# A change to a kernel

A Trainium2 kernel in raw Bass. Each change is traced through the code before it is run; then its result is given, and at the end why.

## The inputs

The reference program's inputs, by name, type and shape:

~~~text
x: float32 [8, 384, 32, 32]
L0_conv_ln_w: float32 [384]
L0_conv_ln_b: float32 [384]
L0_conv_in_proj_w: float32 [1536, 384]
L0_conv_conv_w: float32 [768, 3]
L0_conv_conv_b: float32 [768]
L0_conv_x_proj_w: float32 [56, 768]
L0_conv_dt_proj_w: float32 [768, 24]
L0_conv_dt_proj_b: float32 [768]
L0_conv_A_log: float32 [768, 16]
L0_conv_D: float32 [768]
L0_conv_out_proj_w: float32 [384, 768]
L0_conv_mlp_w1: float32 [1536, 384]
L0_conv_mlp_b1: float32 [1536]
L0_conv_mlp_w2: float32 [384, 1536]
L0_conv_mlp_b2: float32 [384]
L1_conv_gate_w: float32 [384, 4]
L1_conv_gate_b: float32 [4]
L1_conv_w1: float32 [4, 384, 384]
L1_conv_b1: float32 [4, 384]
L1_conv_w2: float32 [4, 384, 384]
L1_conv_b2: float32 [4, 384]
~~~

## The kernel

This version passes the check below. Parts that the changes do not touch are left out, as marked.

~~~python
from contextlib import ExitStack
from itertools import islice
import numpy as np
import concourse.bass as bass
from concourse import mybir
F32 = mybir.dt.float32
F32R = mybir.dt.float32r
ALU = mybir.AluOpType
ACT = mybir.ActivationFunctionType
AX = mybir.AxisListType
P = 128
NB, C, L = 8, 384, 1024
T = 512
HALVES = L // T
NU = NB * HALVES
# ... lines 16 to 18 left out
E, KTOP = 4, 2
KC, KD, KH = C // P, DI // P, HID // P
CH = T // P
G3 = 3
# ... lines 23 to 25 left out
GN_CH = C // 32
NBB = 3
BIAS = (0, 4, KD, 2 * KD)
BIAS_AFTER = {("MU", 0): 0, ("VAR", 0): 1, ("XM", KD - 1): 2}
HH = KH // 2
NDA = 2
NHT = 2
# ... lines 33 to 38 left out
ORDER = ("Y3 Y4 pad:3:0:0 Y5 pad:5:3:11 DT3 GN0 pad:5:19:8 O0 DT4 DT5 O1 O2 MU0 M1.0 M1.1 M1.2 "
         "M1.3 pad:1:6:1 VAR0 M1.4 pad:0:7:3 M1.5 pad:1:0:0 pad:2:4:2 XM0 XM1 XM2 M2.0 pad:3:6:0 "
         "XM3 M2.1 pad:0:9:5 XM4 XM5 M2.2 Z0 Z1 XP0 Z2 M1.6 pad:0:3:0 M1.7 M1.8 M1.9 M1.10 M1.11 "
         "pad:3:14:0 Y0 Y1 pad:3:4:0 M2.3 DT0 M2.4 DT1 pad:0:5:0 Y2 M2.5 DT2 Z3 Z4 CT0 Z5")
LAGS = {"Y.dve": 1, "Y.pool": 2, "Z.act": 4, "O.act": 1, "M1.act": 0, "M2.dve": 1, "MU.dve": 1,
        "MU.act": 3, "VAR.act": 1, "VAR.pool": 6, "XM.act": 0, "XM.pool": 2, "XM.act2": 2,
        "XP.act": 11, "XP.sync": 2, "CT.dve": 7, "DT.act": 1, "DT.pool": 6, "GN.act": 2,
# ... lines 46 to 79 left out
class Event:
# ... lines 81 to 85 left out
    def inc_by(self, instruction):
        instruction.then_inc(self.sem, self.step)
    def wait(self, eng, unit, i=None, back=0):
        i = self.per_unit - 1 if i is None else i
        if isinstance(unit.n, int) and unit.n < back:
            return
        eng.wait_ge(self.sem, unit.n * (self.per_unit * self.step)
                    + (self.base + (i + 1 - back * self.per_unit) * self.step))
# ... lines 94 to 116 left out
class Experts:
    def __init__(self, a, big, vv):
# ... lines 119 to 125 left out
        at = 0
        views = {}
        for name, width in (("group", KC * C), ("ones", P), ("b1", E * KC), ("b2", KC * E),
                            ("gate_w", KC * E), ("gate_b", E)):
            views[name] = flat(vv)[:, at:at + width]
            at += width
        self.spare = flat(vv)[:, at:]
# ... lines 133 to 150 left out
class Gate:
    def __init__(self, consts, st1, eps):
# ... lines 153 to 161 left out
        self.lg, self.off = take("a b", NT, E), take("a b", NB, E)
# ... lines 163 to 165 left out
    def stats(self, images, bank, dve=None, act=None, pe=None, dv=None, ac=None, pc=None, only=None,
              meanwhile=None):
        group_stats(dve, act, pe, dv, ac, pc, self.mv[:, :, images, :], self.consts.group, bank,
                    self.tmp[:, :, images], self.gn[:, :, images, :], self.eps, "gn1", only=only,
                    meanwhile=meanwhile)
# ... lines 171 to 190 left out
    def offset_dve(self, eng, dv, images, bank):
        nb = images.stop - images.start
        dv.add(eng.tensor_tensor(
            self.off[:, images, :], self.consts.gate_b[:, None, :].to_broadcast([P, nb, E]),
            bank[:, 0:nb * E].rearrange("p (b e) -> p b e", b=nb), ALU.subtract), "off")
# ... lines 196 to 203 left out
    def logits_dve(self, eng, n, bank):
        b = n // HALVES
        src = bank.rearrange("p (c e) -> p c e", c=CH)[:, :, 0:E]
        return eng.tensor_tensor(
            self.lg[:, n * CH:(n + 1) * CH, :], src,
            self.off[:, b:b + 1, :].to_broadcast([P, CH, E]), ALU.add)
class Chain:
    def __init__(self, sem):
        self.sem, self.n, self.at = sem, 0, {}
    def add(self, instruction, mark=None):
        instruction.then_inc(self.sem, 1)
        self.n += 1
        if mark is not None:
            self.at[mark] = self.n
    def own(self, eng):
        eng.wait_ge(self.sem, self.n)
def shared_groups(m):
    first, last = m * P // GN_CH * GN_CH, ((m + 1) * P - 1) // GN_CH * GN_CH + GN_CH - 1
    return range(first // P, last // P + 1)
def group_stats(dve, act, pe, dv, ac, pc, mv, group, bank, tmp, gn, eps, tag, affine=False,
                only=None, meanwhile=None):
# ... lines 225 to 227 left out
    if pe is not None:
        for src, dst, mark in ((mv[:, :, :, 0], mean_ps, "mean"), (tmp, var_ps, "var")):
            if only not in (None, mark):
                continue
            pe.wait_ge(*dv[tag + (" mv" if mark == "mean" else " sq")])
# ... lines 233 to 238 left out
    if dve is not None:
# ... lines 240 to 247 left out
        if meanwhile:
            meanwhile()
# ... lines 250 to 257 left out
    if act is not None:
        act.wait_ge(pc[0], pc[1] + 2)
        if affine:
            act.activation(gn[:, :, :, 1], var_ps, ACT.Ln, bias=eps[:, 0:1]).then_inc(ac[0], 1)
# ... lines 262 to 264 left out
        else:
            act.activation(gn[:, :, :, 1], var_ps, ACT.Sqrt, bias=eps[:, 0:1]).then_inc(ac[0], 1)
def layer0(nc, a, sem, psum, ident, st1, gn0, eps, x_d, x1_d, b_d, big, vv, consts, gate):
    with ExitStack() as ctx:
# ... lines 269 to 276 left out
        dt_b = sb("dt_b", [P, KD])
# ... lines 278 to 284 left out
        xn = sb("xn", [P, 2, KC, T])
# ... lines 286 to 315 left out
        small = [(conv_w, "conv_w"), (conv_b, "conv_b"), (dt_b, "dt_b"), (d_sk, "D"),
# ... lines 317 to 324 left out
        with nc.Block() as block:
            @block.vector
            def _(eng):
# ... lines 328 to 331 left out
                for h in range(HALVES):
                    eng.wait_ge(s_xs[h], 16)
                    for k in range(KC):
                        dv.add(eng.bn_stats(st0[:, k, 0, h, :], xn[:, h, k, :]))
# ... lines 336 to 344 left out
            marks = {k: (dv.sem, v) for k, v in dv.at.items()}
            @block.sync
            def _(eng):
                for h in range(HALVES):
                    eng.dma_start(xn[:, h, :, :], x_d[0, :, :, h * T:(h + 1) * T])\
# ... lines 350 to 359 left out
            def _(eng):
                eng.preload_act_table_set("natural_log_exp_and_others")
# ... lines 362 to 407 left out
        e_dp, e_sp = ev("dt_proj", KD), ev("softplus", 4 * KD)
        e_dt, e_w = ev("dt", KD), ev("dt_x", KD)
        freed = {"Y": ("post", lambda i: (e_yz, i)), "Z": ("mid", lambda i: (e_sz, i)),
                 "GN": ("pre", lambda i: None),
                 "O": ("post", lambda i: (e_t, i)), "M1": ("post", lambda i: (e_ge, i)),
                 "M2": ("post", lambda i: (e_x1, i)), "MU": ("pre", lambda i: (e_ce, KC - 1)),
                 "VAR": ("pre", lambda i: (e_rs, 0)), "XM": ("pre", lambda i: (e_xe, i)),
                 "XP": ("pre", lambda i: (e_db, 0)), "CT": ("pre", lambda i: (e_cc, 0)),
                 "DT": ("pre", lambda i: (e_sp, 4 * i + 1))}
        def entry(word):
# ... lines 418 to 422 left out
            if (name, int(i)) in (("Y", 0), ("Y", 1), ("Y", 2), ("DT", 3), ("DT", 4), ("DT", 5)):
# ... lines 424 to 430 left out
        def bank(name, i):
            return dense[place[(name, i)] % NDB]
        s_stat, s_rpe, s_ract = sem("stat_done"), sem("gn_rest_pe"), sem("gn_rest_act")
        s_rpool = sem("gn_rest_pool")
        in_first = [next(q for q, s in enumerate(order) if q % NDB == r and s[0] != "post")
                    for r in range(NDB)]
        rest_pos = max(in_first)
        assert rest_pos > place[("MU", 0)]
# ... lines 439 to 441 left out
        def bank_free(eng, units, name, i):
# ... lines 443 to 447 left out
            if same:
                kind, _, _, (event, at) = same[-1]
                event.wait(eng, units[kind], at)
                return
            for kind, ahead in (("post", -1), ("mid", 0), ("pre", 1)):
                same = [s for q, s in enumerate(order) if q % NDB == pos % NDB and s[0] == kind]
                n = units["step"] - 1 + ahead
                if same and 0 <= n < NU:
                    event, at = same[-1][3]
                    event.wait(eng, Unit(n // HALVES, n % HALVES), at)
# ... lines 458 to 473 left out
        def scan_pool(eng, u, k):
# ... lines 475 to 499 left out
            first = vv[:, k % 2, :, 0]
            e_v.inc_by(eng.tensor_tensor(first, first, hl[:, n, js], ALU.add))
# ... lines 502 to 525 left out
        def last_act(eng, u, k):
            g, n = scan_of(k)
            scanned(eng, u, G3 * k + G3 - 1)
            eng.activation(hl[:, n, G3 * g:G3 * g + G3], hh[:, k % 2, :, T - 1],
                           ACT.Copy).then_inc(s_hl, 1)
        def wait_last(eng, u, k):
            eng.wait_ge(s_hl, u.b * SLOTS + (k + 1))
        def scan_dve(eng, u, k, i):
# ... lines 534 to 537 left out
            elif i == 0 or (u.n == 0 and k == 0):
                e_v.wait(eng, u, k)
            if i == 0:
# ... lines 541 to 546 left out
                elif not u.half and k >= 2:
# ... lines 548 to 554 left out
        def spread_act(eng, u, k, c):
# ... lines 556 to 560 left out
            elif before >= NYS:
# ... lines 562 to 565 left out
            e_sc.inc_by(eng.activation(yq[:, g, :] if n == FIRST else ys[:, before % NYS, :],
                                       ht[c % NHT][:, 0:G3 * P], ACT.Copy,
# ... lines 568 to 589 left out
        def init_act(eng, u, k, c):
# ... lines 591 to 595 left out
            e_in.inc_by(eng.activation(y_part(g, c), ht[c % NHT][:, 0:G3 * P], ACT.Copy,
                                       scale=ct[:, u.half, c, n:n + 1]))
        def scan_pe(eng, u, k, c):
            at = CH * k + c - NHT
            back, last = (0, (at // CH, at % CH)) if at >= 0 else (1, (SLOTS - 1, CH + at))
            if last in INITS:
                e_in.wait(eng, u, INITS.index(last), back=back)
            elif spread(*last):
# ... lines 604 to 612 left out
        def exp_table(eng):
            eng.preload_act_table_set("natural_log_exp_and_others")
# ... lines 615 to 617 left out
        def stream_sync(eng, u, q):
# ... lines 619 to 621 left out
            elif r < 3:
# ... lines 623 to 626 left out
        def stages_of(units):
# ... lines 628 to 660 left out
            def z_stage(j):
                def pe(eng):
                    bank_free(eng, units, "Z", j)
                    for k in range(KC):
                        ins = eng.matmul(bank("Z", j)[:, :], w_in[:, k, DI + j * P:DI + (j + 1) * P],
                                         xn[:, w.half, k, :], start=(k == 0), stop=(k == KC - 1))
# ... lines 667 to 669 left out
                def act(eng):
                    for q in batch(j, ZB):
                        e_gt.wait(eng, w, q, back=1)
                        e_zp.wait(eng, w, q)
                        e_sz.inc_by(eng.activation(sz[:, q, :], bank("Z", q)[:, :], ACT.Silu,
                                                   bias=b_in[:, KD + q:KD + q + 1]))
# ... lines 676 to 678 left out
            def o_stage(m):
                def pe(eng):
                    if m == 0 and u.n == 0:
                        eng.wait_ge(s_wout, 16)
                    bank_free(eng, units, "O", m)
                    for k in range(KD):
                        if m == 0:
                            e_gt.wait(eng, u, k)
                        ins = eng.matmul(bank("O", m)[:, :], w_out[:, k, m * P:(m + 1) * P],
# ... lines 688 to 691 left out
                def act(eng):
# ... lines 693 to 695 left out
                    e_t.inc_by(eng.activation(tt[:, m, :], bank("O", m)[:, :], ACT.Copy))
                st[("O", m)] = (6, {"pe": (0, pe), "act": (lag("O", m, "act"), act)})
            def m1_stage(m):
                q = m // 2 + (3 if m >= HH else 0)
                def pe(eng):
                    bank_free(eng, units, "M1", m)
# ... lines 702 to 706 left out
                    for k in range(KC):
                        ins = eng.matmul(bank("M1", m)[:, :], w[:, m % 2, k, :], tt[:, k, :],
# ... lines 709 to 712 left out
                def act(eng):
                    for i in batch(m, MB):
# ... lines 715 to 721 left out
                        e_ge.inc_by(eng.activation(hid[:, i % HH, :], bank("M1", i)[:, :], ACT.Gelu,
                                                   bias=b1[:, i:i + 1]))
                    exp_table(eng)
                st[("M1", m)] = (3, {"pe": (0, pe)} | ({"act": (lag("M1", m, "act"), act)} if batch(m, MB) else {}))
# ... lines 726 to 757 left out
            def load_x():
                def sync(eng):
# ... lines 760 to 764 left out
                    e_xin.inc_by(eng.dma_start(xn[:, v.half, :, :], x_half(x_d, v)))
                def act(eng):
                    if v.n == HALVES:
                        eng.wait_ge(s_rpool, 4)
                    e_gb.inc_by(eng.activation(
                        gnb[:, v.half, :, :], gn0[:, :, v.ds(), :].rearrange("p k o s -> p (k o) s"),
                        ACT.Copy))
                    e_gb.wait(eng, v)
                    e_xin.wait(eng, v)
                    for k in range(KC):
                        e_gn.inc_by(eng.activation(
                            xn[:, v.half, k, :], xn[:, v.half, k, :], ACT.Identity,
                            bias=gnb[:, v.half, k, 0:1], scale=gnb[:, v.half, k, 1:2]))
                return sync, act
            def mu_stage():
                def pe(eng):
                    bank_free(eng, units, "MU", 0)
                    e_gn.wait(eng, v)
                    for k in range(KC):
                        ins = eng.matmul(bank("MU", 0)[:, :], mean_w, xn[:, v.half, k, :],
# ... lines 785 to 787 left out
                def dve(eng):
                    e_mu.wait(eng, v)
                    for k in range(KC):
                        e_ce.inc_by(eng.tensor_tensor(xn[:, v.half, k, :], xn[:, v.half, k, :],
                                                      bank("MU", 0)[:, :], ALU.subtract))
                        yield
                def act(eng):
                    e_m2.wait(eng, v, back=3)
                    for k in range(KC):
                        e_ce.wait(eng, v, k)
                        e_sq.inc_by(eng.activation(hid[:, KC + k, :], xn[:, v.half, k, :],
                                                   ACT.Square))
                st[("MU", 0)] = (3, {"pe": (0, pe), "dve": (lag("MU", 0, "dve"), dve),
                                     "act": (lag("MU", 0, "act"), act)})
            def var_stage():
# ... lines 803 to 810 left out
                def act(eng):
                    e_xh.wait(eng, v, back=1)
                    e_var.wait(eng, v)
                    e_rs.inc_by(eng.activation(rstd[:, :], bank("VAR", 0)[:, :], ACT.Ln,
                                               bias=eps[:, 0:1]))
                    e_rs.wait(eng, v, 0)
                    e_rs.inc_by(eng.activation(rstd[:, :], rstd[:, :], ACT.Exp, scale=-0.5))
                def pool(eng):
                    e_rs.wait(eng, v)
                    for k in range(KC):
                        e_xh.inc_by(eng.tensor_tensor(xn[:, v.half, k, :], xn[:, v.half, k, :],
# ... lines 822 to 824 left out
            def xm_stage(j):
                def pe(eng):
# ... lines 827 to 830 left out
                    for k in range(KC):
                        ins = eng.matmul(bank("XM", j)[:, :], w_in[:, k, j * P:(j + 1) * P],
                                         xn[:, v.half, k, :], start=(k == 0), stop=(k == KC - 1))
# ... lines 834 to 836 left out
                def act(eng):
                    if j == 0 and v.n == 0:
                        eng.wait_ge(s_bias, 2)
# ... lines 840 to 846 left out
                    ps, w, c = bank("XM", j), conv_w[:, j, :], conv_c[:, j, :]
                    if v.n == 0:
                        eng.activation(xm[:, j % 2, 0, :], ps[:, :], ACT.Identity,
                                       bias=b_in[:, j:j + 1])
                        e_xe.inc_by(eng.activation(xc[:, 0, j, :], ps[:, :], ACT.Identity,
                                                   scale=w[:, 2:3], bias=c[:, 2:3]))
                        return
                    if not v.half:
                        eng.activation(halo[:, j, 0:2], ps[:, T - 2:T], ACT.Identity,
                                       scale=w[:, 0:1], bias=c[:, 0:1])
                        eng.activation(halo[:, j, 2:3], ps[:, T - 1:T], ACT.Identity,
                                       scale=w[:, 1:2], bias=c[:, 1:2])
                    for tap in range(2):
                        eng.activation(xm[:, j % 2, tap, :], ps[:, :], ACT.Identity,
                                       scale=w[:, tap:tap + 1], bias=c[:, tap:tap + 1])
                    e_xe.inc_by(eng.activation(xc[:, v.half, j, :], ps[:, :], ACT.Identity,
                                               scale=w[:, 2:3], bias=c[:, 2:3]))
# ... lines 864 to 888 left out
                def silu(eng):
                    for i in batch(j, XB if v.n else KD):
                        e_cv.wait(eng, v, 2 * i + 1)
                        y = xc[:, v.half, i, :]
                        e_xc.inc_by(eng.activation(y, y, ACT.Silu, bias=conv_b[:, i:i + 1]))
# ... lines 894 to 898 left out
            def xp_stage():
# ... lines 900 to 910 left out
                def act(eng):
# ... lines 912 to 915 left out
                    e_db.inc_by(eng.activation(dbc[0:NX, :], bank("XP", 0)[0:NX, :], ACT.Copy))
# ... lines 917 to 929 left out
                    yield 0.5
                def dve(eng):
                    e_ct.wait(eng, v)
                    c_t = bank("CT", 0)[:, :].rearrange("p (c r) -> p c r", c=CH)
                    e_cc.inc_by(eng.tensor_copy(ct[:, v.half, :, :], c_t[:, :, RANK + NS:NX]))
                st[("CT", 0)] = (0.5, {"pe": (0, pe), "dve": (lag("CT", 0, "dve"), dve)})
            def dt_stage(v, j):
                group = G3 * NS * (j // G3 + 1)
                def pe(eng):
                    bank_free(eng, units, "DT", j)
                    if j == 0:
                        e_db.wait(eng, v)
                    e_dp.inc_by(eng.matmul(bank("DT", j)[:, :], w_dt[:, j * P:(j + 1) * P],
# ... lines 943 to 948 stand in the diff
                    e_w.wait(eng, v, j, back=1)
                    if j < 3:
                        e_dt.wait(eng, v, KD - 3 + j, back=1)
                    else:
                        e_dt.wait(eng, v, j - 3)
# ... lines 954 to 965 stand in the diff
                    e_dt.inc_by(eng.tensor_tensor(sa, sa, sb_, ALU.add))
# ... lines 967 to 973 stand in the diff
                if u.n == 0:
                    eng.wait_ge(s_rpool, 4)
                e_st.wait(eng, u, back=1)
                e_bn.wait(eng, u, back=1)
                e_xr.inc_by(eng.dma_start(xr[:, :, :], x_half(x_d, u)))
            def store_x1(eng):
                e_x1.wait(eng, u)
                e_st.inc_by(eng.dma_start(x_half(x1_d, u), xr[:, :, :]))
            loads = {}
            if u:
                for j in range(G3, KD):
                    y_stage(u, j)
                for m in range(KC):
# ... lines 987 to 993 left out
                for q in range(3, 12):
                    h, r = (q - 3) // 6, (q - 3) % 6
                    at = ("M1", HH * h + 2 * r + 1) if r < 3 else ("M2", KC * h + r - 3)
                    loads[at] = [lambda eng, q=q: stream_sync(eng, u, q)]
# ... lines 998 to 1005 left out
            if v:
# ... lines 1007 to 1016 left out
                loads["first"] = [load]
# ... lines 1018 to 1022 left out
        s_scaled, s_bmm, s_bias = sem("w_in_scaled"), sem("bias_mm"), sem("bias_copied")
        def scale_dve(eng):
# ... lines 1025 to 1040 left out
        def bias_dve(eng):
            eng.wait_ge(s_bmm, 2)
            eng.tensor_copy(b_in[:, 0:KD], psum[1][:, 0:KD]).then_inc(s_bias, 1)
            eng.wait_ge(s_bias, 1)
            eng.tensor_tensor(conv_c[:, :, :], conv_w[:, :, :],
                              b_in[:, 0:KD, None].to_broadcast([P, KD, 3]),
                              ALU.mult).then_inc(s_bias, 1)
        def bias_z_dve(eng):
            eng.wait_ge(s_bmm, 3)
            eng.tensor_copy(b_in[:, KD:2 * KD], psum[1][:, KD:2 * KD]).then_inc(s_bias, 1)
        rv = Chain(sem("gn_rest_dve"))
        rest = (mv0[:, :, 1:NB, :], tmp0[:, :, 1:NB], gn0[:, :, 1:NB, :])
        def stat_load(eng, n):
            if n - HALVES >= len(landing):
                eng.wait_ge(s_stat, n - HALVES - len(landing) + 1)
# ... lines 1056 to 1058 left out
        def stat_dve(eng, n):
# ... lines 1060 to 1063 left out
            ins.then_inc(s_stat, 1)
        def rest_moments(eng):
            eng.wait_ge(s_stat, NU - HALVES)
# ... lines 1067 to 1070 left out
        def rest_marks():
            return {k: (rv.sem, v) for k, v in rv.at.items()}
# ... lines 1073 to 1079 left out
        def rest_stages():
# ... lines 1081 to 1084 left out
            def mean_pe(eng):
                event, at = rest_before
                event.wait(eng, Unit(0, 0), at)
# ... lines 1088 to 1090 left out
            def mean_dve(eng):
                eng.wait_ge(s_rpe, 1)
                rv.add(eng.tensor_scalar(r_gn[:, :, :, 0], mean_ps, -1.0, None, ALU.mult),
                       "rest mean")
            def mean_pool(eng):
                eng.wait_ge(*rest_marks()["rest mean"])
# ... lines 1097 to 1106 left out
            def var_act(eng):
                eng.wait_ge(s_rpe, 2)
                eng.activation(r_gn[:, :, :, 1], var_ps, ACT.Ln, bias=eps[:, 0:1])\
# ... lines 1110 to 1117 left out
            return {("R", "mean"): (0, {"pe": (0, mean_pe), "dve": (1, mean_dve),
                                        "pool": (1, mean_pool)}),
                    ("R", "var"): (0, {"pe": (0, var_pe), "act": (1, var_act),
                                       "pool": (2, var_pool)})}
        def with_rest(entries):
            started = False
            for e in entries:
                if e[0] in ("mid", "pre") and not started:
                    started = True
                    yield ("pre", "R", "mean", None)
                yield e
                if e[0] != "pad" and e[1:3] == ("MU", 0):
                    yield ("pre", "R", "var", None)
# ... lines 1131 to 1137 left out
        places = [xn[:, 0, :, :], xn[:, 1, :, :], xc[:, 0, 0:KC, :], xc[:, 0, KC:2 * KC, :]]
# ... lines 1139 to 1141 left out
        def gate_marks():
            return {k: (gv.sem, v) for k, v in gv.at.items()}
# ... lines 1144 to 1152 left out
        def gate_stages():
            st = {}
            def chain_dve(eng):
# ... lines 1156 to 1160 left out
                gate.stats(images, gbank, dve=eng, dv=gv, ac=(s_gact, 0), pc=(s_gpe, 0))
# ... lines 1162 to 1165 left out
            def mean_pe(eng):
                eng.wait_ge(s_small1, 16 * len(consts.loads))
                gate.stats(images, gbank, pe=eng, dv=gate_marks(), pc=(s_gpe, 0), only="mean")
                yield
            def var_pe(eng):
                gate.stats(images, gbank, pe=eng, dv=gate_marks(), pc=(s_gpe, 0), only="var")
                yield
            def var_act(eng):
                gate.stats(images, gbank, act=eng, ac=(s_gact, 0), pc=(s_gpe, 0))
# ... lines 1175 to 1182 left out
            st[("G", "mean")] = (0, {"pe": (0, mean_pe), "dve": (0, chain_dve)})
            st[("G", "var")] = (0, {"pe": (0, var_pe), "act": (0, var_act)})
            st[("G", "off")] = (0, {"pe": (0, offset_pe), "dve": (0, offset_dve)})
            def logits_stage(n):
                i, j, h = n % 4, n // HALVES, n % HALVES
                def pe(eng):
                    if n:
                        eng.wait_ge(s_egc, n)
                        if n == 2:
                            eng.wait_ge(*gate_marks()["off"])
# ... lines 1193 to 1203 left out
                def act(eng):
                    eng.wait_ge(s_egm, n + 1)
                    if n >= 2:
                        eng.wait_ge(s_egt, n - 1)
                    eng.activation(gate.glt[:, h, :], glp[h][:, 0:P], ACT.Copy)\
                       .then_inc(s_egc, 1)
                def dve(eng):
                    if n:
                        eng.wait_ge(s_egt, n)
                        gate.logits_dve(eng, n - 1, gtp[1 - h]).then_inc(s_elg, 1)
                    if n and n % HALVES == 0 and j + 1 < EARLY:
                        eng.wait_ge(s_egm, n)
                        gate.weights(eng, j + 1, (j + 1) % 2).then_inc(s_egs, 1)
                st[("G", n)] = (0, {"pe": (0, pe), "dve": (0, dve)}
                                | ({"act": (0, act)} if n < EARLY * HALVES else {}))
            for n in range(EARLY * HALVES + 1):
                logits_stage(n)
            return st
        def with_gate(entries):
            after = {("O", 0): "mean", ("O", 1): "var", ("M1", 0): "off"}
            logits = iter(range(EARLY * HALVES + 1))
            for e in entries:
                yield e
                if e[0] == "pad":
                    continue
                if e[1:3] in after:
                    yield ("post", "G", after[e[1:3]], None)
                elif e[1] in ("M1", "M2"):
                    n = next(logits, None)
                    if n is not None:
                        yield ("post", "G", n, None)
        def parts_of(f, eng):
            parts = f(eng)
            if parts is not None:
                yield from parts
            else:
# ... lines 1240 to 1243 left out
        def step(eng, name, n):
            posts, scan, pres = (Unit(m // HALVES, m % HALVES) if 0 <= m < NU else None
# ... lines 1246 to 1250 left out
            if n == 0:
                st.update(rest_stages())
                entries = list(with_rest(plan))
            if n == NU:
                st.update(gate_stages())
                entries = list(with_gate(plan))
            phase = True if posts and pres else "pre" if pres else "post"
            total = sum(s[0] for s in st.values())
            total += sum(s[1][phase] for s in plan if s[0] == "pad")
            per = total / DENSE_SLOTS
            end = SLOTS + 6
            at = [[] for _ in range(end)]
            pe_parts, done, latest = [], 0.0, 0
# ... lines 1264 to 1270 stand in the diff
                at[0] += between["first"]
            for entry in entries:
                if entry[0] == "pad":
                    pe_parts.append(entry[1][phase])
                    done += pe_parts[-1]
                    continue
                _, sname, i, _ = entry
                if (sname, i) not in st:
                    continue
                work, parts = st[(sname, i)]
                done += work
                slot = min(int((done - 1e-6) / per), SLOTS - 1)
# ... lines 1283 to 1286 left out
                for e, (lag, f) in sorted(parts.items(), key=lambda x: x[0][-1] != "0"):
                    if e.rstrip("02") == "act":
                        act_slot = max(slot + lag, act_slot)
                        if sname in ("Z", "M1") or e == "act2":
                            bursts.add(act_slot + 1)
                    if e.rstrip("02") == name and e != "pe":
                        latest = max(slot + lag, latest)
                        at[latest].append(f)
                if n == -1 and name == "dve":
                    at[latest] += between[sname] if sname in between else ()
                    between[sname] = []
                    at[latest] += list(islice(stats, spare.get((sname, i), 0)))
                if name == "sync":
                    for f in loads.get((sname, i), []):
                        at[end - 1 if f is last_store else slot].append(f)
            if name == "sync":
                at[0][0:0] = loads.get("first", [])
            if n == -1:
                if name == "sync":
                    at[0] += [lambda eng, m=m: stat_load(eng, m)
                              for m in others[len(landing):]]
                if name == "dve":
                    at[end - 1] += [bias_z_dve]
            if n == 0:
# ... lines 1311 to 1321 stand in the diff
                        yield f
                    else:
                        yield from f(eng)
            work_left, spent = run(), 0.0
            def dense_pe(until):
                nonlocal spent
                while spent < until:
                    w = next(work_left, None)
                    if w is None:
                        break
                    spent += w
            queue = []
            def dense_dve(count):
                given = 0
                while queue and given < count:
                    if next(queue[0], StopIteration) is StopIteration:
# ... lines 1338 to 1340 left out
            for k in range(end):
# ... lines 1342 to 1387 left out
                elif name == "dve":
                    queue += [parts_of(f, eng) for f in at[k]]
# ... lines 1390 to 1401 left out
                else:
                    for f in at[k]:
                        f(eng)
        def program(eng, name):
            if name == "act":
                exp_table(eng)
            for n in range(-1, NU + 1):
# ... lines 1409 to 1439 left out
def layer1(nc, a, sem, x1_stored, psum, ident, eps, x1_d, w_d, out_d, consts, big, gate):
    with ExitStack() as ctx:
# ... lines 1442 to 1446 left out
        xg_hi = sb("xg_hi", [P, 2, KC, T], F32R)
        xg_lo = sb("xg_lo", [P, 2, KC, T], F32R)
        hb_hi = sb("hb_hi", [P, 2, KC, T], F32R)
        hb_lo = sb("hb_lo", [P, 2, KC, T], F32R)
        xb = sb("xb", [P, 2, KC, T])
        flat = big[:, :, :].rearrange("p j t -> p (j t)")
        half = 2 * KC * T
        xg = flat[:, 0:half].rearrange("p (h k t) -> p h k t", h=2, k=KC)
# ... lines 1455 to 1457 left out
        extra = sb("extra", [P, 4, T])
# ... lines 1459 to 1461 left out
        first_h = [[extra[:, m, :] for m in range(KC)], [hb[:, 0, m, :] for m in range(KC)],
                   [hb[:, 1, m, :] for m in range(KC)],
                   [extra[:, KC, :], land[:, 4 * T:5 * T], land[:, 5 * T:6 * T]]]
# ... lines 1465 to 1492 left out
        e_ng, e_nh, e_nl = ev("normed", KC), ev("normed_hi", KC), ev("normed_lo", KC)
# ... lines 1494 to 1498 left out
        def wait_image(event, eng, b, back=0):
# ... lines 1500 to 1503 left out
            eng.matmul(bank, w[0], lo, start=False, stop=False)
            return eng.matmul(bank, w[1], hi, start=False, stop=stop)
        def hidden_mm(eng, u, h, q):
            e, m = q // KC, q % KC
            if q >= len(hbank):
                e_rl.wait(eng, u, q - len(hbank))
            else:
                e_rl.wait(eng, u, E * KC + q - len(hbank), back=1)
            for k in range(KC):
                if q == 0:
                    e_nl.wait(eng, u, k)
                mm = product(eng, hbank[q % 4][:, :], 0, e, k, m, xg_hi[:, h, k, :],
                             xg_lo[:, h, k, :], k == 0, k == KC - 1)
            e_w1.inc_by(mm)
        def normalise(eng, name, b, h):
            u = Unit(b, h)
            if name == "dve":
                wait_image(e_lx[h], eng, b)
                if isinstance(b, int) and b == 0:
                    x1_stored.wait(eng, Unit(NB - 1, 1))
                    eng.wait_ge(s_wlo, E - 1)
                e_w1.wait(eng, u, back=2)
                for k in range(KC):
                    s = [gn1[:, k, bass.ds(b, 1), i] for i in range(2)]
                    e_ng.inc_by(eng.tensor_scalar(xg[:, h, k, :], xb[:, h, k, :], s[0], s[1],
                                                  ALU.subtract, ALU.mult))
                for k in range(KC):
                    e_nh.wait(eng, u, k)
                    e_nl.inc_by(eng.tensor_tensor(xg_lo[:, h, k, :], xg[:, h, k, :],
                                                  xg_hi[:, h, k, :].bitcast(F32), ALU.subtract))
            if name == "act":
                e_w1.wait(eng, u, back=2)
                for k in range(KC):
                    e_ng.wait(eng, u, k)
                    e_nh.inc_by(eng.activation(xg_hi[:, h, k, :], xg[:, h, k, :], ACT.Copy))
        def load_x1(eng, b, h):
            src = slice(h * T, (h + 1) * T)
            e_lx[h].inc_by(eng.dma_start(xb[:, h, :, :], x1_d[bass.ds(b, 1), :, :, src]
                                         .rearrange("o p k l -> (o p) k l")))
        def body(eng, name, b, first=False, last=False):
            for h in range(HALVES):
                u = Unit(b, h)
                begun = first and h == 0
                def hidden(e, m):
                    return first_h[e][m] if begun else hb[:, e % 2, m, :]
                following = (b, 1) if h == 0 else (b + 1, 0)
                if begun or (last and h):
                    following = None
                if name == "sync":
                    if not first:
                        wait_image(e_so[h], eng, b, back=1)
                    src = slice(h * T, (h + 1) * T)
                    if not first:
# ... lines 1557 to 1560 left out
                if name == "pe":
                    for e in range(E + 1):
                        if e < E and not begun:
                            for m in range(KC):
                                if KC * e + m >= (AHEAD if first else 0):
# ... lines 1566 to 1568 left out
                        if e >= 1:
                            if begun:
# ... lines 1571 to 1583 left out
                if name == "act":
                    eng.wait_ge(e_lw[h].sem, b * (16 * KTOP) + 16 * KTOP)
                    if begun:
                        eng.wait_ge(s_wlo, 2 * E)
                        eng.wait_ge(*gate_marks()["b2k"])
                    def coef_act(e):
                        e_hc.wait(eng, u, KC * e + KC - 1, back=1)
                        e_cb.inc_by(eng.activation(cf[:, e, :], wb[:, h, 0, :], ACT.Copy,
                                                   scale=pres[:, 0, e:e + 1]))
                    for e in range(1 if begun else E):
                        coef_act(e)
                    for e in range(E):
# ... lines 1596 to 1599 left out
                        for m in range(KC + 1):
                            if m < KC and not begun:
                                q = KC * e + m
                                e_w1.wait(eng, u, q)
                                e_rl.inc_by(eng.activation(hb[:, e % 2, m, :], hbank[q % 4][:, :],
                                                           ACT.Relu, bias=consts.b1[:, e, m:m + 1]))
                            if m:
                                e_hc.wait(eng, u, KC * e + m - 1)
                                e_hh.inc_by(eng.activation(hb_hi[:, e % 2, m - 1, :],
                                                           hidden(e, m - 1), ACT.Copy))
                        if begun and e + 1 < E:
                            coef_act(e + 1)
                        if e == 2 and following:
                            normalise(eng, name, *following)
                if name == "dve":
# ... lines 1615 to 1619 left out
                    if not begun:
                        for e in range(E):
                            coef_dve(e)
                    for e in range(E):
                        if begun:
# ... lines 1625 to 1637 left out
                        if e == 0:
                            for k in range(KTOP):
                                for m in range(KC):
                                    if k:
                                        e_xs.wait(eng, u, m)
                                    else:
                                        e_ng.wait(eng, u, m)
                                    e_xs.inc_by(eng.scalar_tensor_tensor(
                                        out=xb[:, h, m, :], in0=wb[:, h, k, :],
                                        scalar=b2k[:, k, m:m + 1],
                                        in1=xb[:, h, m, :],
                                        op0=ALU.mult, op1=ALU.add))
                        if e == 2 and following:
                            normalise(eng, name, *following)
                    if not (last and h):
                        e_w2.wait(eng, u)
                    for k in range(KC):
                        if last and h:
                            eng.wait_ge(s_last, k + 1)
                        e_xs.wait(eng, u, KC + k)
                        e_o.inc_by(eng.tensor_tensor(xb[:, h, k, :], xb[:, h, k, :], acc[k][:, :],
                                                     ALU.add))
                if name == "store" and not (last and h):
                    e_o.wait(eng, u)
                    dst = slice(h * T, (h + 1) * T)
                    e_so[h].inc_by(eng.dma_start(out_d[bass.ds(b, 1), :, :, dst].rearrange(
                        "o p k l -> (o p) k l"), xb[:, h, :, :]))
        def gate_dve(eng):
            gate.aggregate(eng, dv, EARLY)
            split_low(eng, (0,))
            gate.stats(last, psum[4], dve=eng, dv=dv, ac=(s_act, 0), pc=(s_pe, 0),
                       meanwhile=lambda: split_low(eng, (1, 2)))
            gate.scale(eng, dv, last)
            dv.own(eng)
            gate.weights(eng, EARLY, 0).then_inc(s_gsb, 1)
            normalise(eng, "dve", 0, 0)
            eng.wait_ge(s_pe, 3)
            gate.offset_dve(eng, dv, last, psum[6])
            for i in range(E):
                dv.add(eng.memset(rk[:, :, i], float(E - 1 - i)))
            split_low(eng, range(E - 1, 2 * E - 2))
            dv.own(eng)
            for h in range(HALVES):
                eng.wait_ge(s_gt, h + 1)
                gate.logits_dve(eng, EARLY * HALVES + h, gtp[h][:, 0:P]).then_inc(s_lg, 1)
            eng.wait_ge(s_lg, HALVES)
            dv.add(eng.tensor_reduce(mx[:, :], lg[:, :, :], AX.X, ALU.max))
            dv.own(eng)
            dv.add(eng.tensor_tensor(lg[:, :, :], lg[:, :, :],
                                     mx[:, :, None].to_broadcast([P, NT, E]), ALU.subtract),
                   "shifted")
            eng.wait_ge(s_act, 2)
# ... lines 1690 to 1727 left out
            dv.add(eng.tensor_tensor(tw[:, 1, :], tw[:, 1, :], tw[:, 0, :], ALU.subtract),
                   "second - first")
# ... lines 1730 to 1751 left out
            normalise(eng, "dve", 0, 1)
            split_low(eng, (2 * E - 2, 2 * E - 1))
        def gate_marks():
            return {k: (dv.sem, v) for k, v in dv.at.items()}
# ... lines 1756 to 1767 left out
        def split_low(eng, which):
            for q in which:
                i, e = q // E, q % E
                eng.wait_ge(s_split, q + 1)
                eng.tensor_tensor(w_lo[i][:, e, :, :], w_raw[i][:, e, :, :],
                                  w_hi[i][:, e, :, :].bitcast(F32),
                                  ALU.subtract).then_inc(s_wlo, 1)
        def split_high(eng, which):
            for q in which:
                i, e = q // E, q % E
                eng.activation(w_hi[i][:, e, :, :], w_raw[i][:, e, :, :],
                               ACT.Copy).then_inc(s_split, 1)
        def first_relu(eng, q):
            e, m = q // KC, q % KC
            if m == 0 and e:
                eng.wait_ge(s_wlo, (E, E, E + 2, E + 2)[e])
            e_w1.wait(eng, Unit(0, 0), q)
            e_rl.inc_by(eng.activation(first_h[e][m], hbank[q % 4][:, :], ACT.Relu,
                                       bias=consts.b1[:, e, m:m + 1]))
        def first_mm(eng, q):
            u, e, m = Unit(0, 0), q // KC, q % KC
            if m == 0:
                eng.wait_ge(s_wlo, e + 1)
            if q >= len(hbank):
                e_rl.wait(eng, u, q - len(hbank))
            for k in range(KC):
                if q == 0:
                    e_nl.wait(eng, u, k)
                mm = product(eng, hbank[q % 4][:, :], 0, e, k, m, xg_hi[:, 0, k, :],
                             xg_lo[:, 0, k, :], k == 0, k == KC - 1)
            e_w1.inc_by(mm)
        def gate_act(eng):
            split_high(eng, range(E))
            gate.stats(last, psum[4], act=eng, ac=(s_act, 0), pc=(s_pe, 0))
            split_high(eng, (E,))
            normalise(eng, "act", 0, 0)
            split_high(eng, (E + 1,))
            for h in range(HALVES):
                eng.wait_ge(s_gm, h + 1)
                eng.activation(gate.glt[:, h, :], glp[h][:, 0:P], ACT.Copy).then_inc(s_gc, 1)
            split_high(eng, (E + 2, E + 3))
            for q in range(0, 2):
                first_relu(eng, q)
            eng.wait_ge(*gate_marks()["shifted"])
            eng.activation(lg[:, :, :], lg[:, :, :], ACT.Exp).then_inc(s_act, 1)
            for q in range(2, 8):
                first_relu(eng, q)
            eng.wait_ge(*gate_marks()["second - first"])
            eng.activation(tw[:, 1, :], tw[:, 1, :], ACT.Exp).then_inc(s_act, 1)
            first_relu(eng, 8)
            normalise(eng, "act", 0, 1)
            for q in range(9, E * KC):
                first_relu(eng, q)
        def gate_pe(eng):
            marks = gate_marks()
            gate.stats(last, psum[4], pe=eng, dv=marks, pc=(s_pe, 0))
            eng.wait_ge(*marks["gm"])
            gate.offset_pe(eng, last, psum[6]).then_inc(s_pe, 1)
            eng.wait_ge(s_gsb, 1)
            for h in range(HALVES):
                eng.wait_ge(s_x[h], 16)
                if h == 0:
                    eng.wait_ge(s_act, 1)
                gate.logits_pe(eng, glp[h], 0, last_x[h]).then_inc(s_gm, 1)
            first_mm(eng, 0)
            eng.wait_ge(*marks["off"])
            for h in range(HALVES):
                eng.wait_ge(s_gc, h + 1)
                eng.transpose(gtp[h][:, 0:P], gate.glt[:, h, :], ident[:, :]).then_inc(s_gt, 1)
            for q in range(1, 7):
                first_mm(eng, q)
            eng.wait_ge(*marks["chosen"])
            eng.matmul(psum[5][:, 0:KTOP * E], consts.ones, pf[:, :, :].rearrange(
                "p k e -> p (k e)"), start=True, stop=True).then_inc(s_pe, 1)
            for q in range(7, 9):
                first_mm(eng, q)
            eng.wait_ge(*marks["weights"])
            eng.transpose(psum[4][:, 0:P], tw[:, :, :].rearrange("p k t -> p (k t)"),
                          ident[:, :]).then_inc(s_pe, 1)
            for q in range(9, E * KC):
                first_mm(eng, q)
            for q in range(AHEAD):
                hidden_mm(eng, Unit(0, 1), 1, q)
        def last_stores(eng):
            u = Unit(NB - 1, 1)
            for k in range(KC):
                e_o.wait(eng, u, k)
                eng.dma_start(out_d[NB - 1, :, k, T:2 * T], xb[:, 1, k, :]).then_inc(s_out, 16)
            eng.wait_ge(s_out, 16 * KC)
        def program(eng, name):
            body(eng, name, 0, first=True)
            with eng.Fori(1, NB - 1) as b:
                body(eng, name, b)
            body(eng, name, NB - 1, last=True)
        with nc.Block() as block:
            @block.vector
# ... lines 1864 to 1893 left out
def kernel(**inputs):
# ... lines 1895 to 1906 left out
    arrays = {
# ... lines 1908 to 1916 left out
        "dt_b": cols(l0("dt_proj_b"), KD),
# ... lines 1918 to 1941 left out
~~~

## The check

Each version is built for the chip and then run in the instruction-level simulator with its race detector on. The run must end, and the outputs must be finite and agree with the reference within bounds. A version can fail by a data race, a semaphore race, a deadlock, NaN or inf, wrong values, a read of memory that it has not written, or a refusal by the build. The simulator fills memory that was never written with NaN and refuses most reads of bytes that still belong to an earlier tile.

## Change 1, to the kernel above

~~~diff
--- before.py
+++ after.py
@@ -943,6 +943,7 @@
                                            dbc[:, :], start=True, stop=True))
                     yield 1
                 sa, sb_ = dt[:, j, :], sp[:, j % 3, :]
+                first = v.n == 0 and j < G3
                 def act(eng):
                     if j % G3 == 0:
                         e_da.wait(eng, v, group - 1, back=1)
@@ -954,12 +955,20 @@
                     e_dp.wait(eng, v, j)
                     ps = bank("DT", j)[:, :]
                     e_sp.inc_by(eng.activation(sb_, ps, ACT.Abs, bias=dt_b[:, j:j + 1]))
-                    e_sp.inc_by(eng.activation(sa, ps, ACT.Relu, bias=dt_b[:, j:j + 1]))
+                    if not first:
+                        e_sp.inc_by(eng.activation(sa, ps, ACT.Relu, bias=dt_b[:, j:j + 1]))
                     e_sp.wait(eng, v, 4 * j)
                     e_sp.inc_by(eng.activation(sb_, sb_, ACT.Exp, scale=-1.0))
                     e_sp.wait(eng, v, 4 * j + 2)
                     e_sp.inc_by(eng.activation(sb_, sb_, ACT.Ln, bias=1.0))
+                def relu_dve(eng, j):
+                    e_sp.wait(eng, v, 4 * j)
+                    e_sp.inc_by(eng.tensor_scalar(dt[:, j, :], bank("DT", j)[:, :], dt_b[:, j:j + 1],
+                                                  0.0, ALU.add, ALU.max))
                 def pool(eng):
+                    if first:
+                        for i in range(j if j == 0 else j + 1, min(j + 2, G3)):
+                            relu_dve(eng, i)
                     if j % G3 == 0:
                         e_v.wait(eng, v, NS * (j // G3 + 1) - 1, back=1)
                     e_sp.wait(eng, v, 4 * j + 3)
@@ -967,7 +976,7 @@
                     e_dt.wait(eng, v, j)
                     e_w.inc_by(eng.tensor_tensor(wu[:, j, :], dt[:, j, :], xc[:, v.half, j, :],
                                                  ALU.mult))
-                second = "dve" if v.n == 0 and j < G3 else "pool"
+                second = "dve" if first else "pool"
                 st[("DT", j)] = (1, {"pe": (0, pe), "act": (lag("DT", j, "act"), act),
                                      second: (lag("DT", j, "pool"), pool)})
             def load_xr(eng):
@@ -1264,7 +1273,7 @@
             bursts, act_slot = set(), 0
             others = range(HALVES, NU)
             stats = iter([lambda eng, m=m: stat_dve(eng, m) for m in others])
-            between = {"first": list(islice(stats, 4)), "MU": [scale_dve, next(stats)],
+            between = {"first": list(islice(stats, 3)), "MU": [scale_dve, *islice(stats, 2)],
                        "VAR": [bias_dve, *islice(stats, 3)]}
             spare = {("XM", 2): 1, ("XM", KD - 1): 4, ("DT", 0): 1}
             if n == -1 and name == "dve":
@@ -1311,11 +1320,11 @@
                 if name == "dve":
                     at[0][0:0] = [rest_moments]
                 if name in ("act", "pool"):
-                    eng.wait_ge(s_stat, NU - HALVES)
+                    at[0][0:0] = [lambda eng: eng.wait_ge(s_stat, NU - HALVES)]
                 if name == "pe":
                     eng.wait_ge(s_bias, 3)
                 if name == "act":
-                    eng.wait_ge(s_bias, 3)
+                    at[0].insert(1, lambda eng: eng.wait_ge(s_bias, 3))
             def run():
                 for f in pe_parts:
                     if isinstance(f, int):
~~~

### Trace

1. Hunks in order.
   - `dt_stage`, new name `first`: true for unit 0 and j = 0, 1, 2.
   - `act`: the Relu into `dt[:, j, :]`, which gave the second of four `e_sp` increments, is dropped when `first`.
   - `relu_dve`: a DVE `tensor_scalar` reads PSUM bank DT j and `dt_b`, writes `dt[:, j, :]` and increments `e_sp`. It is called from `pool`, which runs on DVE in these cases.
   - `second` now uses `first`, with the same value.
   - `between`: one statistics entry moves from "first" to "MU".
   - Step 0: the ACT and Pool wait on `s_stat`, and the ACT wait on `s_bias`, move from immediate emission to the front of `at[0]`.

2. Operands of the new instruction. The input is an fp32 PSUM bank of 512 columns. The scalars are `dt_b[:, j:j + 1]`, a [P, 1] column, and the immediate 0.0. The output is fp32 SBUF. DVE may read PSUM, and only one tensor input lies there. `max(ps + dt_b, 0)` equals the old Relu with bias. Both operands are in `layer0` scope.

3. Loop coverage. For j = 0 the range is (0, min(2, 3)), so relus 0 and 1 run. For j = 1 the range is (2, 3), so relu 2 runs. For j = 2 the range is (3, 3), which is empty. Each relu runs once and before its own `tensor_tensor(sa, sa, sb_, ALU.add)`. The parameter `j` of `relu_dve` shadows the outer one, so bank, column and wait use the right index.

4. Can the engines block each other? `e_sp` has a step of one and `wait(unit 0, i)` asks for i + 1.
   - j = 0: Abs0 makes 1. Exp0 waits for 1. Relu0 waits for 1. Ln0 waits for index 2, value 3, so it needs Abs0, Exp0 and Relu0. Ln0 makes 4.
   - j = 1: Abs1 makes 5 and relu1 waits for 5. DVE sits on relu1 before add0, but Abs1 needs only Ln0 and the DT1 matmul. The `back=1` waits return at once for unit 0.
   - j = 2: relu2 waits for 9, which needs Ln1. Ln1 needs relu1, already issued. No cycle shows in the printed lines.

5. Are the waits inside the stage unambiguous now that two engines increment `e_sp`? Values 4j + 1 can come only from Abs j, because Ln of the previous index needed three increments first. The wait for 4j + 3 needs all of Abs, Exp and Relu, whichever comes last. The wait for 4j + 4 in `pool` needs Ln j too. These four are sound joins.

6. Value 4j + 2 is different. Before the change one ACT queue gave Abs, Relu, Exp and Ln, so 4j + 2 meant Abs and Relu had finished. Now, after Abs j, both Exp j on ACT and Relu j on DVE wait only for 4j + 1. Nothing orders one before the other, so either can supply increment 4j + 2. Does anyone wait for that value? The table has `"DT": ("pre", lambda i: (e_sp, 4 * i + 1))`, and `event.wait(eng, units[kind], at)` turns index 4i + 1 into value 4i + 2. It is the bank release, unchanged by the diff.

7. Is that release used for i = 0, 1 or 2 in step -1, or does another wait cover it? NDB is in a left-out line, so several values are tried. Counting the words of ORDER without pads gives DT0 = 40, DT1 = 42, DT2 = 45, CT0 = 48. Only "pre" work exists in step -1.
   - NDB 2: DT0 and DT1 share a residue, so DT1 waits for DT0 at value 2.
   - NDB 3: DT1 and DT2 share, value 6; DT2 and CT0 share, value 10.
   - NDB 4: DT0 and CT0 share, value 2.
   - NDB 5: DT0 and DT2 share, value 2.
   - NDB 6: DT1 and CT0 share, value 6.
   
   `ht` has NHT = 2 banks, each used over 384 fp32 columns, besides the dense banks, so with eight banks more than 6 dense ones is unlikely. Each candidate has a PE wait in step -1 on the ambiguous value. The release for the next step would be helped by `s_bias` 3, which `bias_z_dve` gives after the relus on DVE, but that comes too late for these pairs.

8. Consequence, with i = 0: Abs0 gives 1 and Exp0 gives 2. PE passes its bank wait and the next matmul or transpose writes the bank, while Relu0 may still be reading it on DVE. The Trainium skill's page "PSUM — Partial Sum Buffer" says that a TensorE write with a VectorE read on one bank and quadrant at once is a collision, and asks for a semaphore guard by bank. The guard no longer covers the second reader. The primary fault is the wait: different increments, unordered with each other, can meet it. The overwrite needs the Exp-first schedule.

9. Do durations exclude Exp finishing first? Relu is a 512-column DVE read of PSUM and Exp is a 512-column ACT operation in SBUF. By the cycle table in the skill's page "VectorE: DVE Perf Modes" that is (120 + 512)/0.96, about 658 ns, against (224 + 512)/1.2, about 613 ns. They are close, and nothing forces Relu first.

10. Statistics count. Old: 4 + 1 + 3 + spare 6 = 14. New: 3 + 2 + 3 + 6 = 14, and `others` has 14 entries. The order is kept by the one iterator. This part closes.

11. Moved waits. For ACT, `at[0][0:0]` puts the `s_stat` wait first and `insert(1, ...)` puts `s_bias` second, so all of `at[0]` stays behind them. Scan work emitted before the entries of slot 0 would no longer be held. Lines 1342 to 1387, which decide this, are left out, so no finding rests on it.

12. Weighing. Arithmetic, coverage and progress hold. The release wait at 4i + 2 is met by either Exp i or Relu i, with any plausible bank count, already in step -1. The race detector should object to the semaphore first; the PSUM overwrite is its possible follow-up. The forecast is a semaphore race, with a data race as second choice.

Verdict before the run: it fails with a semaphore race (chance of passing: 7 in 100).

### Result

The version failed with a semaphore race.

~~~text
SemaphoreRace: PE (I-24045) waits for semaphore $165 softplus >= 2, which can be met by Activation (I-16364) (incremented it to 1), DVE (I-257) (incremented it to 2) and also by Activation (I-16364) (incremented it to 1), Activation (I-16366) (incremented it to 3): on hardware the wait may pass after either.
~~~

## Trying a fix

Steps 6 to 8 found this fault. Activation I-16364 is `Abs` 0, I-16366 is `Exp` 0 and DVE I-257 is relu 0. PE I-24045 is a bank release at index 4 * 0 + 1, value 2, which either successor of `Abs` 0 meets.

~~~diff
--- before.py
+++ after.py
@@ -414,5 +414,5 @@
                  "VAR": ("pre", lambda i: (e_rs, 0)), "XM": ("pre", lambda i: (e_xe, i)),
                  "XP": ("pre", lambda i: (e_db, 0)), "CT": ("pre", lambda i: (e_cc, 0)),
-                 "DT": ("pre", lambda i: (e_sp, 4 * i + 1))}
+                 "DT": ("pre", lambda i: (e_sp, 4 * i + 2))}
         def entry(word):
             if word.startswith("pad"):
~~~

Index 4i + 2 asks for value 4i + 3, which needs Abs, Exp and Relu of tile i, because Ln waits for that same value. Both PSUM readers are then done in every unit, and Exp needs no later PE work, so no cycle appears. The remaining risk is a fault hidden so far: the moved `s_stat` waits may leave early scan work in left-out lines unguarded. Chance of passing: 80 in 100.

The patched version passed the check.

The run confirms that the release at value 4i + 3 passes the check with the three relus kept on DVE; the patched version was not run on a chip. The patch cures the fault. It holds PE behind Exp in every unit, although the ambiguity was confined to i = 0, 1 and 2 of unit 0, so elsewhere it orders the bank's next write after Exp without need. A separate event for those relus would be another place.

## Why change 1 failed

The rule is in the message: a wait for a count is unsound if an increment that it did not count can stand in for one that it counted and is ordered neither after the wait nor after the increments that it counted. In the passing kernel Abs, Relu, Exp and Ln all ran on Activation. That one queue put Relu ahead of Exp, so 4i + 2 meant that both readers of the PSUM bank were done.

On a chip the result could be wrong. If Exp finishes first, PE may write the bank while DVE reads it. The Trainium skill's PSUM page calls that a collision, with an error status and wrong read data. Not run on a chip.

The trace in hindsight. The forecast was right, and by the real cause. Step 6 decided it, with the bank release as the wait concerned.

Recounted: ORDER places DT0, DT1, DT2 and CT0 at 40, 42, 45 and 48; statistics are 14 before and after; the times come to 658 ns and 613 ns.

Step 7 rested on the left-out NDB. Value 2 fits its candidates 2, 4 and 5, while 3 and 6 give other values in step -1. Step 4 assumed a zero base, which the 2 in the message supports.

Step 11 stayed open over left-out lines. The patched version keeps the moved waits and the regrouped statistics and passed, so the check found no fault in them. The PSUM overwrite named in step 8 is closed there by the later release, with Relu still on DVE.

To carry over. When one of several increments of a shared semaphore moves to another engine, list every wait on it, bank-release tables included, and check that each value waited for still implies that the instructions its waiter needs have completed. A wait remains a sound join where its value counts all of the unordered increments and every later increment is ordered behind them or behind the wait.
